# Graph layer with edge-selected attention correction, linear map, residual and normalisation

A Trainium2 kernel in raw Bass, and a series of changes to it. Each change is traced through the code, then its result is given.

The adjacency arrives through a ring of eight buffers and the scalar engine casts it into `adjT`; TensorE then sums neighbours tile by tile, with `x` split into a high and a low fp16 half. Meanwhile the adjacency value of each edge pair is found in two ways: Pool's indirect DMAs look up the first `LOOKED` columns, and a packed bit table, one-hot rows in `hot` and the `look`, `pick` and `select` steps serve the rest. Up to 64 surviving edges go into slots, get attention scores and correct the result, and a general branch handles overflow. A second aggregation (`mix_rows`) and a linear map follow, then the residual and the row normalisation. Each engine runs its own program, and hand-counted semaphores order every hand-over of SBUF and PSUM buffers between them.

## The inputs

The reference program's inputs, by name, type and shape:

~~~text
x: float32 [1354, 512]
adj: float32 [1354, 1354]
L0_gnn_rel_pair_index: int32 [10000, 2]
L0_gnn_Wq: float32 [512, 512]
L0_gnn_bq: float32 [512]
L0_gnn_Wk: float32 [512, 512]
L0_gnn_bk: float32 [512]
L1_gnn_weight: float32 [512, 512]
L1_gnn_bias: float32 [512]
~~~

## The kernel

This version passes the check below. Parts that the changes do not touch are left out, as marked.

~~~python
import numpy as np
import concourse.bass as bass
from concourse import mybir
from contextlib import ExitStack
N = 1354
H = 512
E = 10000
HEADS = 8
DK = H // HEADS
P = 128
T = (N + P - 1) // P
LAST = N - (T - 1) * P
NP = T * P
KF = H // P
EP = 125
EC = E // EP
SLOTS = 64
TOP = 8
LOOKED = 40
LEFT = EC - LOOKED
EB = 4
LOOKS = (LEFT + EB - 1) // EB
HOT_PARTS = 3
WORDS_BEFORE = {2: (2,), 3: (3, 4), 4: (5, 6), 5: (7, 8), 6: (9, 10)}
FOLDS_AFTER = {0: (2,), 2: (3, 4), 3: (5, 6), 4: (7, 8), 5: (9, 10)}
COEFS_AFTER = {1: (2, 3), 2: (3, 5), 3: (5, 7), 4: (7, 9), 5: (9, 11)}
MIDDLE = 6
LOOKS_WITHIN = {T - 4: (0, 1), T - 3: (2, 3), T - 2: (4, 5), T - 1: (6, 7)}
LOOKS_IN_MIX = {2: 8, 4: 9}
SELECTS_IN_SUMS = 6
SELECTS_IN_MIX = {6: (6, 7)}
LOOKED_FIRST = LOOKED - 4
BIAS_ROW = SLOTS - 1
EARLY = 3
SPANS = [(0, 512), (512, 1024), (1024, N)]
UNITS = KF * len(SPANS)
HALF = H // 2
BIASES = 2 * KF
OUTS = 6
STAGES = 3
RING = 8
YS = 4
GW = H + 2
XS = 64.0
WS = 256.0
TINY = float(np.float32(1e-7))
A0 = float(np.float32(np.exp(-1e-7)))
EPS = 1e-5
FAR = 4096.0
GONE = -1e30
def resnorm_graph(nc, x, adj, pairs, pairs_left, bq, bk, w1, b1, adj_t, wq_t, wk_t, adj_diag, out):
    f32, f16, i32 = mybir.dt.float32, mybir.dt.float16, mybir.dt.int32
    i16, u8 = mybir.dt.int16, mybir.dt.uint8
    ALU, ACT, AX = mybir.AluOpType, mybir.ActivationFunctionType, mybir.AxisListType
    width = [P] * (T - 1) + [LAST]
    with ExitStack() as ctx:
        def sb(name, shape, dt=f32):
            return ctx.enter_context(nc.sbuf_tensor(name, shape, dt))
        def sem(name):
            return ctx.enter_context(nc.semaphore(name))
        row_dram = nc.dram_tensor("row_dram", [LEFT * EP], f16, kind="Internal").ap()
        col_dram = nc.dram_tensor("col_dram", [LEFT * EP], u8, kind="Internal").ap()
        sums_dram = nc.dram_tensor("sums_dram", [NP, GW], f32, kind="Internal").ap()
        adjT_dram = nc.dram_tensor("adjT_dram", [NP, NP], f16, kind="Internal").ap()
        live_map = nc.dram_tensor("live_map", [N, N], f32, kind="Internal").ap()
        live_flat = live_map.rearrange("i (j o) -> (i j) o", o=1)
        adj_flat = adj.rearrange("i (j o) -> (i j) o", o=1)
        x_sb = sb("x_sb", [P, T, H])
        xs = sb("xs", [P, 2, T, H], f16)
# ... lines 70 to 143 left out
        def take(n):
            nonlocal at
            at += n
            return raw[:, at - n:at]
        EXTRA = SLOTS + 3
# ... lines 149 to 170 left out
        tr = [ctx.enter_context(nc.psum_tensor(f"tr{i}", [P, 512], f32)) for i in range(3)]
        tr16 = [b[:, :].bitcast(f16) for b in tr]
        acc = [ctx.enter_context(nc.psum_tensor(f"acc{i}", [P, 512], f32)) for i in range(5)]
        WORD, PRE, TOT, MANY, CMP = 0, EC, EC + TOP, EC + 2 * TOP, EC + 2 * TOP + 4
        edges_loaded, left_loaded, w1_loaded, wq_loaded, wk_loaded, bias_loaded = map(sem, ("edges_loaded", "left_loaded", "w1_loaded", "wq_loaded", "wk_loaded", "bias_loaded"))
        x_loaded = [sem(f"x_loaded{i}") for i in range(T)]
        adj_loaded = [sem(f"adj_loaded{i}") for i in range(RING)]
        diag_loaded, counts_stored, idx_ready, edges_looked_up = map(sem, ("diag_loaded", "counts_stored", "idx_ready", "edges_looked_up"))
        last_looked_up = sem("last_looked_up")
        row_stored, col_stored, row_spread, col_spread = map(sem, ("row_stored", "col_stored", "row_spread", "col_spread"))
        adjT_stored = [sem(f"adjT_stored{i}") for i in range(2)]
        y_stored = [sem(f"y_stored{i}") for i in range(YS)]
        pad_zeroed, consts, slot_consts, late_consts, bit_eye_ready = map(sem, ("pad_zeroed", "consts", "slot_consts", "late_consts", "bit_eye_ready"))
        dve_step, pool_step, edges_split = map(sem, ("dve_step", "pool_step", "edges_split"))
        x_hi, x_lo, w1_hi, w1_lo = map(sem, ("x_hi", "x_lo", "w1_hi", "w1_lo"))
        adj_cast, words_done, words_folded, table_ready = map(sem, ("adj_cast", "words_done", "words_folded", "table_ready"))
        hot_ready, looked, picked, selected = map(sem, ("hot_ready", "looked", "picked", "selected"))
        sums_done, coefs_ready = map(sem, ("sums_done", "coefs_ready"))
        y_ready, stats_ready, x1_ready, x1_hi, x1_lo = map(sem, ("y_ready", "stats_ready", "x1_ready", "x1_hi", "x1_lo"))
        mix_done, mix_hi, mix_lo, keys_ready, dots_done = map(sem, ("mix_done", "mix_hi", "mix_lo", "keys_ready", "dots_done"))
        moments_ready, root_ready, slot_moments, slot_root = map(sem, ("moments_ready", "root_ready", "slot_moments", "slot_root"))
        top_ready, top_found, flags_ready, numbered, onehot_ready, compacted = map(sem, ("top_ready", "top_found", "flags_ready", "numbered", "onehot_ready", "compacted"))
        count_ready = sem("count_ready")
        slot_idx_ready, xsub_in, xobj_in, gsub_in = map(sem, ("slot_idx_ready", "xsub_in", "xobj_in", "gsub_in"))
        spread_ready, subs_spread, same_ready = map(sem, ("spread_ready", "subs_spread", "same_ready"))
        xsub_T, xobj_T, xsT_ready, xoT_ready, q_done, k_done = map(sem, ("xsub_T", "xobj_T", "xsT_ready", "xoT_ready", "q_done", "k_done"))
        cols_in, scores_ready, scores_spread = map(sem, ("cols_in", "scores_ready", "scores_spread"))
# ... lines 198 to 207 left out
        def adj_room(t):
            n = t % RING
            if n < STAGES:
                return stage[:, n, :]
            if n < 2 * STAGES:
                return wraw[:, (n - STAGES) * NP:(n - STAGES + 1) * NP]
            return wT[:, :, :, :].rearrange("p n k o -> p (n k o)")[:, (n - 2 * STAGES) * NP:(n - 2 * STAGES + 1) * NP]
        def rows(ap2d, t):
            return ap2d[t * P:t * P + width[t], :]
        KEYS = 1
        KEY_TURNS = 5
        ROWS = KEYS + T * KEY_TURNS
        HEAD_TURNS = 4
        TAIL = 5 + HEADS * HEAD_TURNS
        ROW_TURNS = TAIL + 9
        HALVES = ROWS + T * ROW_TURNS
        MIX = HALVES + 1
        MIX_TURNS = 2
        FINISHED = MIX + KF * MIX_TURNS
        ROW_STEPS = 8 + HEADS * 11 + 3 + 3
        def overflow(eng):
            eng.wait_ge(count_ready, 1)
            return eng.If(eng.value_load(count_i[0:1, 0:1], min_val=0, max_val=E) > SLOTS)
        def general_sp(sp):
# ... lines 232 to 242 left out
            sp.wait_ge(turn, FINISHED)
        def general_pool(pool):
            pool.wait_ge(map_idx_ready, 1)
            pool.wait_ge(map_zeroed, 16 * T)
            for c in range(EC):
                nc.gpsimd.indirect_dma_start(
                    out=live_flat, out_offset=bass.IndirectOffsetOnAxis(ap=ed_idx[0:EP, c:c + 1], axis=0),
                    in_=ones[0:EP, 0:1], in_offset=None, bounds_check=N * N - 1, oob_is_err=False).then_inc(map_marked, 16)
                pool.wait_ge(map_marked, 16 * (c + 1))
            pool.wait_ge(turn, FINISHED)
        def general_pe(pe, base):
            mm = nc.tensor.matmul
# ... lines 255 to 307 left out
        def general_act(act):
            A = nc.scalar
# ... lines 310 to 339 left out
        def general_dve(dve):
            V = nc.vector
# ... lines 342 to 344 left out
            def step(ins):
                nonlocal k
                k += 1
                ins.then_inc(general_step, 1)
                dve.wait_ge(general_step, base + k)
# ... lines 350 to 365 left out
            with dve.Fori(0, T) as t:
# ... lines 367 to 415 left out
                dve.wait_ge(turn, at + TAIL + 8)
                V.tensor_copy(x_sb[:, bass.ds(t, 1), :].rearrange("p o h -> p (o h)"), d_x1).then_inc(turn, 1)
                assert k == ROW_STEPS, k
            with dve.Fori(0, T) as t:
# ... lines 420 to 438 left out
        def out_bank(t):
            return (acc[3], tr[1], acc[2], acc[4], acc[0], acc[1])[t % OUTS]
        def last_bank(half):
            return (out_bank(T - 1), tr[0])[half]
        def sum_bank(i):
            return (acc[0], acc[1], tr[2])[i % 3]
        def mix_bank(u):
            return acc[(2, 4, 0, 1)[u % 4]]
        def y4(t):
            return (y if t % 4 < 2 else xd)[:, t % 2, :]
        def edge_slice(n):
            return slice(n * EB * EP, min((n + 1) * EB, LEFT) * EP)
        @block.sync
        def _(sp):
            sp.dma_start(ed_i[0:EP], pairs.rearrange("(p c) two -> p c two", p=EP)).then_inc(edges_loaded, 16)
            def load_adj(t):
                if t >= RING:
                    sp.wait_ge(adj_cast, t - RING + 1)
                sp.dma_start(adj_room(t), adj_t[t]).then_inc(adj_loaded[t % RING], 16)
            def load_x(t):
                if t == T - 1:
                    sp.wait_ge(pad_zeroed, 1)
                sp.dma_start(x_sb[0:width[t], t, :], rows(x, t)).then_inc(x_loaded[t], 16)
            load_adj(0)
            for t in range(3):
                load_x(t)
            sp.dma_start(left_i, pairs_left).then_inc(left_loaded, 16)
            load_adj(1)
            for t in range(3, T):
                load_x(t)
            for t in range(2, T):
                load_adj(t)
            sp.dma_start(bias_row[:, :], b1.rearrange("(o h) -> o h", o=1)).then_inc(bias_row_loaded, 16)
            for n, b in enumerate((bq, bk)):
                for k in range(KF):
                    sp.dma_start(bias_col[:, n, k:k + 1], b[k * P:(k + 1) * P].rearrange("(p o) -> p o", o=1)).then_inc(bias_loaded, 16)
            sp.wait_ge(adj_cast, T)
            sp.dma_start(w1_raw, w1.rearrange("(k p) o -> p k o", p=P)).then_inc(w1_loaded, 16)
            sp.wait_ge(edges_looked_up, 16 * LOOKED_FIRST)
            for k in range(T):
                if k >= 2:
                    sp.wait_ge(adjT_stored[k % 2], 16 * (k // 2))
                sp.dma_start(adjT_dram[k * P:(k + 1) * P, :], adjT[:, k, :]).then_inc(adjT_stored[k % 2], 16)
            sp.dma_start(wT[:, 0], wq_t.rearrange("(k p) o -> p k o", p=P)).then_inc(wq_loaded, 16)
            sp.dma_start(wT[:, 1], wk_t.rearrange("(k p) o -> p k o", p=P)).then_inc(wk_loaded, 16)
# ... lines 484 to 487 left out
            for t in range(T):
                sp.wait_ge(z_normed, t + 1)
                if t == T - 1:
                    sp.wait_ge(z_half_normed, 1)
                sp.dma_start(rows(out, t), y4(t)[0:width[t]]).then_inc(out_stored[t % 4], 16)
            for b in range(4):
                sp.wait_ge(out_stored[b], 16 * len(range(b, T, 4)))
        @block.gpsimd
        def _(pool):
            nc.gpsimd.memset(x_sb[64:P, T - 1, :], 0.0).then_inc(pad_zeroed, 1)
            pool.wait_ge(pad_zeroed, 1)
            nc.gpsimd.memset(eps[:], EPS).then_inc(consts, 1)
            nc.gpsimd.memset(ones16[:], 1.0).then_inc(pool_step, 1)
            nc.gpsimd.memset(ones[:], 1.0).then_inc(pool_step, 1)
            nc.gpsimd.memset(ident[:], 0.0).then_inc(pool_step, 1)
            pool.wait_ge(pool_step, 3)
            nc.gpsimd.affine_select(out=ident16[:], in_=ones16[:], compare_op=ALU.is_equal, fill=0.0,
                                    base=0, pattern=[[-1, P]], channel_multiplier=1).then_inc(consts, 1)
# ... lines 506 to 508 left out
            nc.gpsimd.iota(row_no[:], pattern=[[P, T]], base=0, channel_multiplier=1,
                           allow_small_or_imprecise_dtypes=True).then_inc(consts, 1)
            nc.gpsimd.affine_select(out=ident[:], in_=ident[:], compare_op=ALU.not_equal, fill=1.0,
                                    base=0, pattern=[[-1, P]], channel_multiplier=1).then_inc(slot_consts, 1)
            nc.gpsimd.affine_select(out=below16[:], in_=ones16[:], compare_op=ALU.is_gt, fill=0.0,
                                    base=0, pattern=[[1, P]], channel_multiplier=-1).then_inc(slot_consts, 1)
            nc.gpsimd.iota(slot_of[:].rearrange("p (a b) -> p a b", a=2), pattern=[[0, 2], [1, SLOTS]], base=0, channel_multiplier=0,
                           allow_small_or_imprecise_dtypes=True).then_inc(slot_consts, 1)
            pool.wait_ge(idx_ready, 1)
            for c in range(LOOKED):
                nc.gpsimd.indirect_dma_start(
                    out=ed_adj[0:EP, c:c + 1], out_offset=None, in_=adj_flat,
                    in_offset=bass.IndirectOffsetOnAxis(ap=ed_idx[0:EP, c:c + 1], axis=0)).then_inc(edges_looked_up if c < LOOKED_FIRST else last_looked_up, 16)
            nc.gpsimd.memset(earlier[:], 1.0).then_inc(late_consts, 1)
            pool.wait_ge(edges_looked_up, 16 * LOOKED_FIRST)
            pool.wait_ge(last_looked_up, 16 * (LOOKED - LOOKED_FIRST))
            for half in range(2):
                pool.wait_ge(late_consts, 1 + half)
                part = earlier[64 * half:64 * half + 64, :]
                nc.gpsimd.affine_select(out=part, in_=part, compare_op=ALU.is_gt, fill=0.0,
                                        base=0, pattern=[[-1, SLOTS]], channel_multiplier=1).then_inc(late_consts, 1)
            pool.wait_ge(late_consts, 3)
            nc.gpsimd.iota(col_no[:], pattern=[[1, NP]], base=0, channel_multiplier=0,
                           allow_small_or_imprecise_dtypes=True).then_inc(late_consts, 1)
            nc.gpsimd.memset(stackL[0:64, :], 1.0).then_inc(ones_laid, 1)
            pool.wait_ge(top_ready, 1)
            for c in range(TOP):
                nc.gpsimd.indirect_dma_start(
                    out=found[0:EP, c:c + 1], out_offset=None, in_=adj_flat,
                    in_offset=bass.IndirectOffsetOnAxis(ap=top_i[0:EP, 3, c:c + 1], axis=0)).then_inc(top_found, 16)
            pool.wait_ge(slot_idx_ready, 1)
            nc.gpsimd.indirect_dma_start(
                out=xobj, out_offset=None, in_=x,
                in_offset=bass.IndirectOffsetOnAxis(ap=slot_i[:, 1:2], axis=0)).then_inc(xobj_in, 16)
            nc.gpsimd.indirect_dma_start(
                out=xsub, out_offset=None, in_=x,
                in_offset=bass.IndirectOffsetOnAxis(ap=slot_i[:, 0:1], axis=0)).then_inc(xsub_in, 16)
            pool.wait_ge(counts_stored, 16)
            for b in range(YS):
                pool.wait_ge(y_stored[b], 16 * len(range(b, T, YS)))
            nc.gpsimd.indirect_dma_start(
                out=gsub, out_offset=None, in_=sums_dram,
                in_offset=bass.IndirectOffsetOnAxis(ap=slot_i[:, 0:1], axis=0)).then_inc(gsub_in, 16)
            pool.wait_ge(ones_laid, 1)
            for b in range(2):
                pool.wait_ge(adjT_stored[b], 16 * len(range(b, T, 2)))
            nc.gpsimd.indirect_dma_start(
                out=stackL[0:BIAS_ROW, :], out_offset=None, in_=adjT_dram,
                in_offset=bass.IndirectOffsetOnAxis(ap=slot_i[0:BIAS_ROW, 0:1], axis=0)).then_inc(cols_in, 16)
            for rows_in in (xsub_in, xobj_in, cols_in, gsub_in):
                pool.wait_ge(rows_in, 16)
            with overflow(pool):
                general_pool(pool)
        @block.scalar
        def _(act):
            def cast_adj(t):
                act.wait_ge(adj_loaded[t % RING], 16 * (t // RING + 1))
                nc.scalar.copy(adjT[:, :, t * P:(t + 1) * P],
                               adj_room(t).rearrange("p (k i) -> p k i", k=T)).then_inc(adj_cast, 1)
            def root(s, floor):
                return nc.scalar.activation(s[:, 10:11], s[:, 7:8], ACT.Sqrt, bias=floor)
            def high_x(t):
                act.wait_ge(x_loaded[t], 16)
                nc.scalar.mul(xs[:, 0, t, :], x_sb[:, t, :], XS).then_inc(x_hi, 1)
            act.dma_start(aii_all, adj_diag).then_inc(diag_loaded, 16)
            act.wait_ge(consts, 1)
# ... lines 575 to 578 left out
            cast_adj(0)
            for t in range(3):
                high_x(t)
            cast_adj(1)
            for t in range(3, T):
                high_x(t)
            act.wait_ge(edges_split, 2)
            act.dma_start(row_dram.rearrange("(c p) -> c p", c=LEFT), row16[:]).then_inc(row_stored, 16)
            act.dma_start(col_dram.rearrange("(c p) -> c p", c=LEFT), col8[:]).then_inc(col_stored, 16)
            cast_adj(2)
            cast_adj(3)
            for i in range(T):
                act.wait_ge(moments_ready, i + 1)
                act.wait_ge(coefs_ready, i + 1)
                root(st[:, i % 2], eps_row[:, i:i + 1]).then_inc(root_ready, 1)
                act.dma_start(sums_dram[i * P:(i + 1) * P, 0:H], y4(i)).then_inc(y_stored[i % YS], 16)
                if i == 1:
                    act.wait_ge(row_stored, 16)
                    act.dma_start(hot[:, :], row_dram.partition_broadcast(P)).then_inc(row_spread, 16)
                    act.wait_ge(col_stored, 16)
                    act.dma_start(cols[:, :], col_dram.partition_broadcast(P)).then_inc(col_spread, 16)
                for t in range(4 + 2 * i, min(6 + 2 * i, T)):
                    cast_adj(t)
                if i == T - 1:
                    act.dma_start(sums_dram.rearrange("(t p) c -> p t c", p=P)[:, :, H:GW], counts[:, :, :]).then_inc(counts_stored, 16)
                act.wait_ge(stats_ready, i + 1)
                nc.scalar.activation(x_sb[:, i, :], y4(i), ACT.Identity, bias=st[:, i % 2, 9:10],
                                     scale=st[:, i % 2, 8:9]).then_inc(x1_ready, 1)
                act.wait_ge(x1_ready, i + 1)
                nc.scalar.mul(x1s[:, 0, i, :], x_sb[:, i, :], XS).then_inc(x1_hi, 1)
            def mix_high(u):
                i, j = SPANS[u // KF]
                act.wait_ge(mix_done, u + 1)
                nc.scalar.mul(mix[:, 0, u % KF, i:j], mix_bank(u)[:, 0:j - i], 1.0 / XS).then_inc(mix_hi, 1)
# ... lines 613 to 626 left out
            last.then_inc(keys_ready, 1)
            act.wait_ge(slot_moments, 1)
            root(st[:, 0], eps[:]).then_inc(slot_root, 1)
            nc.scalar.activation(table_loader[:, 1:2], eps[:], ACT.Exp)
            act.wait_ge(exps_in, 1)
# ... lines 632 to 634 left out
            mix_high(8)
            act.wait_ge(slot_moments, 2)
            root(st[:, 1], eps[:]).then_inc(slot_root, 1)
            mix_high(9)
            act.wait_ge(change_T, 1)
# ... lines 640 to 648 left out
            for t in range(T):
                act.wait_ge(z_moments, t + 1)
                root(st[:, t % 2], eps[:]).then_inc(z_root, 1)
                act.wait_ge(z_stats, t + 1)
                part = y4(t) if t < T - 1 else y4(t)[:, 0:HALF]
                nc.scalar.activation(part, part, ACT.Identity, bias=st[:, t % 2, 9:10],
                                     scale=st[:, t % 2, 8:9]).then_inc(z_normed, 1)
        @block.vector
        def _(dve):
            steps = 0
            def step(ins):
                nonlocal steps
                steps += 1
                ins.then_inc(dve_step, 1)
                dve.wait_ge(dve_step, steps)
            V = nc.vector
# ... lines 665 to 674 left out
            step(V.tensor_tensor(lin, lin, ein, ALU.mult))
            V.tensor_copy(ed_idx[0:EP], lin).then_inc(idx_ready, 1)
            step(V.tensor_tensor(eok, e[:, :, 0], e[:, :, 1], ALU.not_equal))
            step(V.tensor_tensor(eok, eok, ein, ALU.mult))
            step(V.scalar_tensor_tensor(ed_key[0:EP], e[:, :, 0], 2048.0, e[:, :, 1], ALU.mult, ALU.add))
            step(V.scalar_tensor_tensor(ed_key[0:EP], ed_key[0:EP], 1.0, eok, ALU.add, ALU.mult))
            def split_left():
                dve.wait_ge(left_loaded, 16)
                step(V.tensor_copy(left, left_i))
                step(V.tensor_scalar(left_n.bitcast(f32), left, 0.0, float(N), ALU.is_lt, ALU.mult))
                step(V.tensor_tensor(left, left, left_n.bitcast(f32), ALU.add))
                step(V.tensor_copy(left_n, left))
                step(V.tensor_scalar(left_n, left_n, P - 1, None, ALU.bitwise_and))
                V.tensor_copy(row16[:], left_n[:, :, 0]).then_inc(edges_split, 1)
                V.tensor_copy(col8[:], left_n[:, :, 1]).then_inc(edges_split, 1)
            def edge_bits():
                whole, block_no = ed_n[0:EP, LOOKED:EC], ed_block[0:EP, LOOKED:EC]
                step(V.tensor_copy(whole, e[:, LOOKED:EC, 1]))
                step(V.tensor_scalar(block_no, whole, 7, 15, ALU.logical_shift_right, ALU.bitwise_and))
                step(V.tensor_scalar(block_no, block_no, 127, 1 << 23, ALU.add, ALU.mult))
                step(V.tensor_copy(ed_bit[0:EP, LOOKED:EC], block_no.bitcast(f32)))
            def split_x(t):
                dve.wait_ge(x_hi, t + 1)
                V.scalar_tensor_tensor(xs[:, 1, t, :], x_sb[:, t, :], XS, xs[:, 0, t, :],
                                       ALU.mult, ALU.subtract).then_inc(x_lo, 1)
            def fold(i):
                bank, new = tr[i % 2], fold_in[:, i % 2, :]
                dve.wait_ge(words_done, i + 1)
                V.scalar_tensor_tensor(counts[:, i, 0:1], bank[:, P:P + 1], XS, two_c0[:, i:i + 1], ALU.mult, ALU.add).then_inc(dve_step, 1)
                (V.scalar_tensor_tensor(folded[:] if i == 0 else new, ident16[:], diag_bit[:, i:i + 1], bank[:, 0:P], ALU.mult, ALU.add)
                 ).then_inc(words_folded, 1)
                if i:
                    dve.wait_ge(words_folded, i + 1)
                    V.tensor_tensor(folded[:], folded[:], new, ALU.bitwise_or).then_inc(dve_step, 1)
                nonlocal steps
                steps += 2 if i else 1
            def coefs(first, last):
                dve.wait_ge(dve_step, steps)
                col = slice(first, last)
                step(V.reciprocal(gain[:, col], counts[:, col, 0]))
                step(V.tensor_tensor(inv[:, col], gain[:, col], neg_c0[:, col], ALU.mult))
                step(V.tensor_scalar(inv[:, col], inv[:, col], 1.0, None, ALU.add))
                V.scalar_tensor_tensor(eps_row[:, col], inv[:, col], EPS, inv[:, col], ALU.mult, ALU.mult).then_inc(coefs_ready, last - first)
            def moments(s, v):
                step(V.bn_stats(s[:, 0:6], v))
                return V.bn_aggr(s[:, 6:8], s[:, 0:6])
            def scale_shift(s):
                step(V.reciprocal(s[:, 8:9], s[:, 10:11]))
                return V.tensor_scalar(s[:, 9:10], s[:, 6:7], -1.0, s[:, 8:9], ALU.mult, ALU.mult)
            def hot_part(n):
                a, b = LEFT * EP * n // HOT_PARTS, LEFT * EP * (n + 1) // HOT_PARTS
                dve.wait_ge(row_spread, 16)
                V.tensor_scalar(hot[:, a:b], hot[:, a:b], row_no[:, 0:1], None, ALU.is_equal).then_inc(hot_ready, 1)
            def pick(n):
                dve.wait_ge(looked, n + 1)
                dve.wait_ge(col_spread, 16)
                part, bank = edge_slice(n), tr[n % 2]
                V.scalar_tensor_tensor(hot[:, part], cols[:, part], row_no[:, 0:1], bank[:, 0:part.stop - part.start],
                                       ALU.is_equal, ALU.mult).then_inc(picked, 1)
            def mix_low(u):
                i, j = SPANS[u // KF]
                dve.wait_ge(mix_hi, u + 1)
                V.scalar_tensor_tensor(mix[:, 1, u % KF, i:j], mix_bank(u)[:, 0:j - i], 1.0 / XS, mix[:, 0, u % KF, i:j],
                                       ALU.mult, ALU.subtract).then_inc(mix_lo, 1)
# ... lines 739 to 757 left out
            def add_sums(i):
                dve.wait_ge(sums_done, i + 1)
                dve.wait_ge(coefs_ready, i + 1)
                if i >= YS:
                    dve.wait_ge(x1_ready, i - YS + 1)
                    dve.wait_ge(y_stored[i % YS], 16 * (i // YS))
                V.scalar_tensor_tensor(y4(i), sum_bank(i)[:, :], gain[:, i:i + 1], x_sb[:, i, :],
                                       ALU.mult, ALU.add).then_inc(y_ready, 1)
                dve.wait_ge(y_ready, i + 1)
                if i >= 2:
                    dve.wait_ge(x1_ready, i - 1)
                moments(st[:, i % 2], y4(i)).then_inc(moments_ready, 1)
            def scale_shift_of(i):
                dve.wait_ge(root_ready, i + 1)
                scale_shift(st[:, i % 2]).then_inc(stats_ready, 1)
            def low_x1(i):
                dve.wait_ge(x1_hi, i + 1)
                V.scalar_tensor_tensor(x1s[:, 1, i, :], x_sb[:, i, :], XS, x1s[:, 0, i, :],
                                       ALU.mult, ALU.subtract).then_inc(x1_lo, 1)
            for i in range(T):
                add_sums(i)
                for t in FOLDS_AFTER.get(i, ()):
                    fold(t)
                if i in COEFS_AFTER:
                    coefs(*COEFS_AFTER[i])
                if i == T - 1:
                    for n in LOOKS_IN_MIX.values():
                        pick(n)
                if i >= 1 and i < T - 1:
                    low_x1(i - 1)
                scale_shift_of(i)
                if 3 <= i < 3 + HOT_PARTS:
                    hot_part(i - 3)
                if T - 1 in FOLDS_AFTER.get(i, ()):
                    dve.wait_ge(dve_step, steps)
                    V.tensor_copy(table[:], folded[:]).then_inc(table_ready, 1)
                for n in LOOKS_WITHIN.get(i + 1, ()):
                    pick(n)
            low_x1(T - 2)
            low_x1(T - 1)
            V.memset(mix[:, :, :, N:NP], 0.0)
            dve.wait_ge(slot_consts, 3)
            step(V.tensor_copy(slot_no[:, :, :], slot_of[:, :].unsqueeze(2).broadcast_to([P, P, TOP])))
            word, bit, cand, ekey = ed_word[0:EP], ed_bit[0:EP, LOOKED:EC], ed_cand[0:EP], ed_key[0:EP]
            best, ti, got = top_key[0:EP], top_i[0:EP], found[0:EP]
            dve.wait_ge(selected, 1)
            step(V.tensor_copy(word, acc[3][0:EP, WORD:WORD + LEFT]))
            step(V.tensor_tensor(word, word, bit, ALU.bitwise_and))
            step(V.scalar_tensor_tensor(cand[:, LOOKED:EC], word, 0.0, ekey[:, LOOKED:EC], ALU.is_gt, ALU.mult))
            dve.wait_ge(edges_looked_up, 16 * LOOKED_FIRST)
            dve.wait_ge(last_looked_up, 16 * (LOOKED - LOOKED_FIRST))
            step(V.scalar_tensor_tensor(cand[:, 0:LOOKED], ed_adj[0:EP], 1.0, ekey[:, 0:LOOKED], ALU.is_equal, ALU.mult))
            step(V.max(best, cand))
            step(V.tensor_copy(ti[:, 0], best))
            step(V.tensor_scalar(ti[:, 1], ti[:, 0], 11, None, ALU.logical_shift_right))
            step(V.tensor_scalar(ti[:, 2], ti[:, 0], 2047, None, ALU.bitwise_and))
            V.tensor_copy(top3[0:EP, :, 0], ti[:, 1]).then_inc(dve_step, 1)
# ... lines 815 to 844 left out
            step(V.scalar_tensor_tensor(total[:], acc[3][:, MANY:MANY + 1], 2.0 * SLOTS, seen[:, TOP - 1:TOP], ALU.mult, ALU.add))
            V.tensor_scalar(count_i[:], total[:], float(E), None, ALU.min).then_inc(count_ready, 1)
            step(V.tensor_scalar(fits, total[:], float(SLOTS), None, ALU.is_le))
            sub, key, valid = slot[:, 3:4], slot[:, 4:5], slot[:, 2:3]
# ... lines 849 to 972 left out
            def finish_stats(t):
                dve.wait_ge(z_root, t + 1)
                scale_shift(st[:, t % 2]).then_inc(z_stats, 1)
            for t in range(T - 1):
                dve.wait_ge(out_done, t + 1)
                if t >= 4:
                    dve.wait_ge(out_stored[t % 4], 16 * (t // 4))
                V.scalar_tensor_tensor(y4(t), out_bank(t)[:, :], 1.0 / WS, x_sb[:, t, :], ALU.mult, ALU.add).then_inc(z_ready, 1)
                dve.wait_ge(z_ready, t + 1)
                if t >= 2:
                    dve.wait_ge(z_normed, t - 1)
                moments(st[:, t % 2], y4(t)).then_inc(z_moments, 1)
                if t >= 1:
                    finish_stats(t - 1)
# ... lines 987 to 1000 left out
            step(ins)
            V.bn_aggr(st[:, t % 2, 6:8], last_st[:, 0:12]).then_inc(z_moments, 1)
            finish_stats(t)
            dve.wait_ge(z_stats, T)
            V.tensor_scalar(part, part, st[:, t % 2, 8:9], st[:, t % 2, 9:10], ALU.mult, ALU.add).then_inc(z_half_normed, 1)
        @block.tensor
        def _(pe):
            mm = nc.tensor.matmul
            def keep_warm(n):
                for _ in range(n):
                    mm(tr[2][:, 0:P], ones16[:], ones16[:], start=True, stop=True)
            def words(t):
                pe.wait_ge(adj_cast, t + 1)
                if t >= 2:
                    pe.wait_ge(words_folded, t - 1)
                for k in range(T):
                    last = mm(tr[t % 2][:, 0:P + 1], adjT[:, k, t * P:(t + 1) * P], bit_eye[:, k, :], start=(k == 0), stop=(k == T - 1))
                last.then_inc(words_done, 1)
            def sum_neighbours(i, ks):
                for k in ks:
                    if i == 0:
                        pe.wait_ge(x_lo, k + 1)
                    for half in range(2):
                        last = mm(sum_bank(i)[:, :], adjT[0:width[k], k, i * P:(i + 1) * P], xs[0:width[k], half, k, :],
                                  start=(k == 0 and half == 0), stop=(k == T - 1 and half == 1))
                    if k == T - 1:
                        last.then_inc(sums_done, 1)
            def look(n):
                part = edge_slice(n)
                if n == 0:
                    pe.wait_ge(words_folded, T)
                    pe.wait_ge(table_ready, 1)
                pe.wait_ge(hot_ready, -(-part.stop * HOT_PARTS // (LEFT * EP)))
                if n >= 2:
                    pe.wait_ge(picked, n - 1)
                mm(tr[n % 2][:, 0:part.stop - part.start], table[:], hot[:, part], start=True, stop=True).then_inc(looked, 1)
            def select(n):
                pe.wait_ge(picked, n + 1)
                for c in range(n * EB, min((n + 1) * EB, LEFT)):
                    last = mm(acc[3][0:EP, WORD + c:WORD + c + 1], hot[:, c * EP:(c + 1) * EP], ones16[:, 0:1], start=True, stop=True)
                if n == LOOKS - 1:
                    last.then_inc(selected, 1)
            pe.wait_ge(consts, 4 + T)
            keep_warm(40)
            pe.wait_ge(bit_eye_ready, T)
            words(0)
            sum_neighbours(0, range(0, 3))
            words(1)
# ... lines 1049 to 1054 left out
            sum_neighbours(1, range(9, T))
            for i in range(2, T):
                for t in WORDS_BEFORE.get(i, ()):
                    words(t)
                if i >= 3:
                    pe.wait_ge(y_ready, i - 2)
                sum_neighbours(i, range(MIDDLE))
                for n in LOOKS_WITHIN.get(i, ()):
                    look(n)
                if i == T - 1:
                    for n in range(SELECTS_IN_SUMS):
                        select(n)
                sum_neighbours(i, range(MIDDLE, T))
            def mix_rows(first, last):
                for n in range(first, last):
                    u, k = divmod(n, T)
                    i, j = SPANS[u // KF]
                    f = u % KF
                    if k == 0 and 2 <= u < 4:
                        pe.wait_ge(y_ready, T - 3 + u)
                    elif k == 0 and u >= 4:
                        pe.wait_ge(mix_lo, u - 3)
                    if u == 0:
                        pe.wait_ge(x1_lo, k + 1)
                    for half in range(2):
                        ins = mm(mix_bank(u)[:, 0:j - i], x1s[0:width[k], half, k, f * P:(f + 1) * P], adjT[0:width[k], k, i:j],
                                 start=(k == 0 and half == 0), stop=(k == T - 1 and half == 1))
                    if k == T - 1:
                        ins.then_inc(mix_done, 1)
            for n in range(9):
                mix_rows(n, n + 1)
                if n in LOOKS_IN_MIX:
                    look(LOOKS_IN_MIX[n])
                for m in SELECTS_IN_MIX.get(n, ()):
                    select(m)
            select(8)
            select(9)
            mix_rows(11, 13)
            mix_rows(13, 20)
            mix_rows(9, 11)
            mix_rows(20, 54)
            pe.wait_ge(flags_ready, 1)
            mm(acc[3][:, PRE:PRE + TOP], below16[0:EP, :], flag[0:EP, :], start=True, stop=True)
            mm(acc[3][:, MANY:MANY + 1], ones16[0:EP, :], many16[0:EP, :], start=True, stop=True)
            mm(acc[3][:, TOT:TOT + TOP], ones16[0:EP, :], flag[0:EP, :], start=True, stop=True).then_inc(numbered, 1)
            mix_rows(54, 61)
            pe.wait_ge(onehot_ready, 1)
# ... lines 1102 to 1105 left out
            pe.wait_ge(spread_ready, 1)
            mm(tr[0][:, 0:192], ones[0:64, :], spread[0:64, 0:192], start=True, stop=True).then_inc(subs_spread, 1)
            mix_rows(66, 73)
            pe.wait_ge(xobj_in, 16)
# ... lines 1110 to 1118 left out
            def project(bank, n, rows_T):
                for o in range(KF):
                    for k in range(KF):
                        last = mm(bank[:, o * SLOTS:(o + 1) * SLOTS], wT[:, n, k, o * P:(o + 1) * P],
                                  rows_T[:, k * SLOTS:(k + 1) * SLOTS], start=(k == 0), stop=(k == KF - 1))
                return last
# ... lines 1125 to 1136 left out
            pe.wait_ge(scores_ready, 1)
            mm(tr[1][:, :], ones[0:64, :], spread[0:64, :], start=True, stop=True).then_inc(scores_spread, 1)
            mm(tr[2][:, HEADS:HEADS + 1], same[0:64, :], small[0:64, 3:4], start=True, stop=True).then_inc(live_done, 1)
            mix_rows(85, 98)
            pe.wait_ge(shares_ready, 1)
            mm(tr[2][:, :], vsame[0:64, :], xobj[0:64, :], start=True, stop=True).then_inc(mixed, 1)
            mix_rows(98, 112)
            pe.wait_ge(change_ready, 1)
# ... lines 1145 to 1156 left out
            def base(bank, t, columns):
                for k in range(KF):
                    for n, (a, b) in enumerate(((0, 0), (0, 1), (1, 0))):
                        last = mm(bank, mix[:, a, k, t * P:(t + 1) * P], whl[:, b, k, columns], start=(k == 0 and n == 0), stop=False)
                return last
            def correct(bank, t, columns):
                if t == 0:
                    pe.wait_ge(cols_in, 16)
                    pe.wait_ge(low_ready, 1)
                    pe.wait_ge(right_hi, 2)
                    pe.wait_ge(right_lo, 2)
                    pe.wait_ge(biased, 16)
                for half in range(2):
                    last = mm(bank, stackL[:, t * P:(t + 1) * P], stackR[:, half, columns], start=False, stop=(half == 1))
                last.then_inc(out_done, 1)
# ... lines 1172 to 1190 left out
_INS = ['x', 'adj', 'L0_gnn_rel_pair_index', 'pairs_left', 'L0_gnn_bq', 'L0_gnn_bk', 'L1_gnn_weight', 'L1_gnn_bias', 'adj_T', 'L0_gnn_Wq_T', 'L0_gnn_Wk_T', 'adj_diag']
def lay_out(inputs):
    laid = dict(inputs)
    adj = np.asarray(inputs["adj"])
    padded = np.zeros((NP, NP), adj.dtype)
    padded[:N, :N] = adj
    laid["adj_T"] = padded.reshape(T, P, T, P).transpose(0, 3, 2, 1).reshape(T, P, NP)
    pairs = np.asarray(inputs["L0_gnn_rel_pair_index"])
    laid["pairs_left"] = pairs.reshape(EP, EC, 2)[:, LOOKED:].transpose(1, 0, 2)
    laid["adj_diag"] = np.diagonal(padded).reshape(T, P).T
    for name in ("L0_gnn_Wq", "L0_gnn_Wk"):
        laid[name + "_T"] = np.asarray(inputs[name]).T
    return laid
def kernel(**inputs):
# ... lines 1205 to 1211 left out
    for name in _INS:
        a = _np.ascontiguousarray(inputs[name])
        arrays[f"in_{name}"] = a
        args.append(nc.dram_tensor(f"in_{name}", a.shape, _mybir.dt.from_np(a.dtype), kind="ExternalInput").ap())
    args.append(nc.dram_tensor("out_0", (N, H), _mybir.dt.float32, kind="ExternalOutput").ap())
# ... lines 1217 to 1220 left out
~~~

## The check

Each version is built for the chip and then run in the instruction-level simulator with its race detector on. The run must end, and the outputs must be finite and agree with the reference within bounds. A version can fail by a data race (a PSUM bank conflict among them), a semaphore race, a deadlock, NaN or inf, wrong values, a read of memory that it has not written, or a refusal by the build. The simulator fills memory that was never written with NaN and refuses most reads of bytes that still belong to an earlier tile.

## Change 1, to the kernel above

~~~diff
--- before.py
+++ after.py
@@ -176,7 +176,6 @@
         x_loaded = [sem(f"x_loaded{i}") for i in range(T)]
         adj_loaded = [sem(f"adj_loaded{i}") for i in range(RING)]
         diag_loaded, counts_stored, idx_ready, edges_looked_up = map(sem, ("diag_loaded", "counts_stored", "idx_ready", "edges_looked_up"))
-        last_looked_up = sem("last_looked_up")
         row_stored, col_stored, row_spread, col_spread = map(sem, ("row_stored", "col_stored", "row_spread", "col_spread"))
         adjT_stored = [sem(f"adjT_stored{i}") for i in range(2)]
         y_stored = [sem(f"y_stored{i}") for i in range(YS)]
@@ -468,13 +467,19 @@
                 load_x(t)
             for t in range(2, T):
                 load_adj(t)
+            sp.wait_ge(edges_split, 2)
+            sp.dma_start(row_dram.rearrange("(c p) -> c p", c=LEFT), row16[:]).then_inc(row_stored, 16)
+            sp.dma_start(col_dram.rearrange("(c p) -> c p", c=LEFT), col8[:]).then_inc(col_stored, 16)
+            sp.wait_ge(row_stored, 16)
+            sp.dma_start(hot[:, :], row_dram.partition_broadcast(P)).then_inc(row_spread, 16)
+            sp.wait_ge(col_stored, 16)
+            sp.dma_start(cols[:, :], col_dram.partition_broadcast(P)).then_inc(col_spread, 16)
             sp.dma_start(bias_row[:, :], b1.rearrange("(o h) -> o h", o=1)).then_inc(bias_row_loaded, 16)
             for n, b in enumerate((bq, bk)):
                 for k in range(KF):
                     sp.dma_start(bias_col[:, n, k:k + 1], b[k * P:(k + 1) * P].rearrange("(p o) -> p o", o=1)).then_inc(bias_loaded, 16)
             sp.wait_ge(adj_cast, T)
             sp.dma_start(w1_raw, w1.rearrange("(k p) o -> p k o", p=P)).then_inc(w1_loaded, 16)
-            sp.wait_ge(edges_looked_up, 16 * LOOKED_FIRST)
             for k in range(T):
                 if k >= 2:
                     sp.wait_ge(adjT_stored[k % 2], 16 * (k // 2))
@@ -518,10 +523,9 @@
             for c in range(LOOKED):
                 nc.gpsimd.indirect_dma_start(
                     out=ed_adj[0:EP, c:c + 1], out_offset=None, in_=adj_flat,
-                    in_offset=bass.IndirectOffsetOnAxis(ap=ed_idx[0:EP, c:c + 1], axis=0)).then_inc(edges_looked_up if c < LOOKED_FIRST else last_looked_up, 16)
+                    in_offset=bass.IndirectOffsetOnAxis(ap=ed_idx[0:EP, c:c + 1], axis=0)).then_inc(edges_looked_up, 16)
             nc.gpsimd.memset(earlier[:], 1.0).then_inc(late_consts, 1)
-            pool.wait_ge(edges_looked_up, 16 * LOOKED_FIRST)
-            pool.wait_ge(last_looked_up, 16 * (LOOKED - LOOKED_FIRST))
+            pool.wait_ge(edges_looked_up, 16 * LOOKED)
             for half in range(2):
                 pool.wait_ge(late_consts, 1 + half)
                 part = earlier[64 * half:64 * half + 64, :]
@@ -582,9 +586,6 @@
             cast_adj(1)
             for t in range(3, T):
                 high_x(t)
-            act.wait_ge(edges_split, 2)
-            act.dma_start(row_dram.rearrange("(c p) -> c p", c=LEFT), row16[:]).then_inc(row_stored, 16)
-            act.dma_start(col_dram.rearrange("(c p) -> c p", c=LEFT), col8[:]).then_inc(col_stored, 16)
             cast_adj(2)
             cast_adj(3)
             for i in range(T):
@@ -592,11 +593,6 @@
                 act.wait_ge(coefs_ready, i + 1)
                 root(st[:, i % 2], eps_row[:, i:i + 1]).then_inc(root_ready, 1)
                 act.dma_start(sums_dram[i * P:(i + 1) * P, 0:H], y4(i)).then_inc(y_stored[i % YS], 16)
-                if i == 1:
-                    act.wait_ge(row_stored, 16)
-                    act.dma_start(hot[:, :], row_dram.partition_broadcast(P)).then_inc(row_spread, 16)
-                    act.wait_ge(col_stored, 16)
-                    act.dma_start(cols[:, :], col_dram.partition_broadcast(P)).then_inc(col_spread, 16)
                 for t in range(4 + 2 * i, min(6 + 2 * i, T)):
                     cast_adj(t)
                 if i == T - 1:
@@ -804,8 +800,7 @@
             step(V.tensor_copy(word, acc[3][0:EP, WORD:WORD + LEFT]))
             step(V.tensor_tensor(word, word, bit, ALU.bitwise_and))
             step(V.scalar_tensor_tensor(cand[:, LOOKED:EC], word, 0.0, ekey[:, LOOKED:EC], ALU.is_gt, ALU.mult))
-            dve.wait_ge(edges_looked_up, 16 * LOOKED_FIRST)
-            dve.wait_ge(last_looked_up, 16 * (LOOKED - LOOKED_FIRST))
+            dve.wait_ge(edges_looked_up, 16 * LOOKED)
             step(V.scalar_tensor_tensor(cand[:, 0:LOOKED], ed_adj[0:EP], 1.0, ekey[:, 0:LOOKED], ALU.is_equal, ALU.mult))
             step(V.max(best, cand))
             step(V.tensor_copy(ti[:, 0], best))
~~~

The change moves the stores of `row16` and `col8` and the broadcasts into `hot` and `cols` from the scalar queue to the sync queue, counts all lookups on `edges_looked_up`, and drops SP's wait on it. Two things are to be checked: whether the bytes of `hot` and `cols` are free when the broadcasts may land, and whether `edges_split` reaches 2 without work SP issues only after that wait.

`hot_part` rewrites `hot` behind `dve.wait_ge(row_spread, 16)`, `look` reads it behind `hot_ready`, and `pick` overwrites it and reads `cols` behind `looked` and `dve.wait_ge(col_spread, 16)`. `row_spread` and `col_spread` each receive one increment of 16, now from SP, so each wait covers a whole broadcast. The broadcasts wait for `row_stored` and `col_stored`, so they read finished stores. These users all follow the broadcasts, however early those land.

`split_left` gives `edges_split` its two increments after `dve.wait_ge(left_loaded, 16)`, and SP issues that load before `load_adj(1)`. SP's new wait stands behind `load_adj(10)`, which needs `adj_cast` 3. In the kernel above ACT issued `cast_adj(2)`, the third cast, after `act.wait_ge(edges_split, 2)`, so everything SP issued past `load_adj(10)` already followed that count. `edges_split` therefore reaches 2 without it.

The 40 lookups add 640 to `edges_looked_up`, exactly what Pool and DVE wait for. SP's `adjT` stores stay ordered by `sp.wait_ge(adj_cast, T)`.

Verdict: it passes the check.

Result: the version passed the check.

## Change 2, to the kernel above

~~~diff
--- before.py
+++ after.py
@@ -10,13 +10,15 @@
 P = 128
 T = (N + P - 1) // P
 LAST = N - (T - 1) * P
+EVEN = LAST // 16 * 16
+FIRST_BLOCKS = 5
 NP = T * P
 KF = H // P
 EP = 125
 EC = E // EP
 SLOTS = 64
 TOP = 8
-LOOKED = 40
+LOOKED = 44
 LEFT = EC - LOOKED
 EB = 4
 LOOKS = (LEFT + EB - 1) // EB
@@ -26,9 +28,9 @@
 COEFS_AFTER = {1: (2, 3), 2: (3, 5), 3: (5, 7), 4: (7, 9), 5: (9, 11)}
 MIDDLE = 6
 LOOKS_WITHIN = {T - 4: (0, 1), T - 3: (2, 3), T - 2: (4, 5), T - 1: (6, 7)}
-LOOKS_IN_MIX = {2: 8, 4: 9}
+LOOKS_IN_MIX = {2: 8}
 SELECTS_IN_SUMS = 6
-SELECTS_IN_MIX = {6: (6, 7)}
+SELECTS_IN_MIX = {5: (6, 7)}
 LOOKED_FIRST = LOOKED - 4
 BIAS_ROW = SLOTS - 1
 EARLY = 3
@@ -60,6 +62,7 @@
             return ctx.enter_context(nc.semaphore(name))
         row_dram = nc.dram_tensor("row_dram", [LEFT * EP], f16, kind="Internal").ap()
         col_dram = nc.dram_tensor("col_dram", [LEFT * EP], u8, kind="Internal").ap()
+        x1_dram = nc.dram_tensor("x1_dram", [N, H], f32, kind="Internal").ap()
         sums_dram = nc.dram_tensor("sums_dram", [NP, GW], f32, kind="Internal").ap()
         adjT_dram = nc.dram_tensor("adjT_dram", [NP, NP], f16, kind="Internal").ap()
         live_map = nc.dram_tensor("live_map", [N, N], f32, kind="Internal").ap()
~~~

The change raises `LOOKED` from 40 to 44, takes look 9 out of `LOOKS_IN_MIX`, moves selects 6 and 7 one mix step earlier, and adds unused constants and a DRAM tensor. Two things are to be checked: whether every buffer and slice sized by `LEFT` agrees with the new split, and whether `picked` reaches the count that each remaining `select` call waits for.

`LEFT` becomes 36. `row_dram` and `col_dram` hold 36 * 125 = 4500 elements, their stores use `c=LEFT`, and `lay_out` slices `[:, LOOKED:]` into 36 columns. `edge_slice(8)` is 4000 to 4500, and `hot_part` covers 4500 in thirds of 1500. `LOOKED_FIRST` is 40, so the lookups give 640 and 64, as waited for. These sizes agree.

`LOOKS` is now 9. DVE picks 0 to 7 through `LOOKS_WITHIN` and 8 through `LOOKS_IN_MIX`, so `picked` ends at 9. PE still calls `select(8)` and then `select(9)`. The latter has an empty column range, 36 to 36, but it still issues `pe.wait_ge(picked, n + 1)` with the value 10.

PE stands there, ahead of `mix_rows(9, 11)`, whose `n` = 10 ends unit 0 and would raise `mix_done` to 1. ACT's `mix_high` waits for that count, and DVE's `mix_low` waits for `mix_hi`. DVE has no tenth pick to give, so all three engines stay parked.

Verdict: it deadlocks.

Result: the version deadlocked.

~~~text
DeadlockException: Deadlock detected!
simulate(): machine quiescent with 56 timeline(s) still parked — deadlock:
  core 0 I-115: parked on SemWait { wait: SyncWait { sync_type: semaphore, id: 214, ant_name: Some("bias_split"), wait_mode: sem_ge_imm, wait_value: Some(2), wait_reg: None }, receive_overhead_ns: 0 }
  core 0 I-1584: parked on SemWait { wait: SyncWait { sync_type: semaphore, id: 168, ant_name: Some("mix_hi"), wait_mode: sem_ge_imm, wait_value: Some(1), wait_reg: None }, receive_overhead_ns: 7 }
  core 0 I-1586: parked on DeviceAcquire { device: Engine { engine: DVE, component: WAIT_STAGE }, role: OTHER, parts: DeviceParts { mask: 65535, mode: 0 } }
  core 0 I-1588: parked on DeviceAcquire { device: Engine { engine: DVE, component: WAIT_STAGE }, role: OTHER, parts: DeviceParts { mask: 65535, mode: 0 } }
[cut]
~~~

## Change 3, to the kernel above

~~~diff
--- before.py
+++ after.py
@@ -188,7 +188,7 @@
         sums_done, coefs_ready = map(sem, ("sums_done", "coefs_ready"))
         y_ready, stats_ready, x1_ready, x1_hi, x1_lo = map(sem, ("y_ready", "stats_ready", "x1_ready", "x1_hi", "x1_lo"))
         mix_done, mix_hi, mix_lo, keys_ready, dots_done = map(sem, ("mix_done", "mix_hi", "mix_lo", "keys_ready", "dots_done"))
-        moments_ready, root_ready, slot_moments, slot_root = map(sem, ("moments_ready", "root_ready", "slot_moments", "slot_root"))
+        mean_ready, squares_ready, root_ready, slot_moments, slot_root = map(sem, ("mean_ready", "squares_ready", "root_ready", "slot_moments", "slot_root"))
         top_ready, top_found, flags_ready, numbered, onehot_ready, compacted = map(sem, ("top_ready", "top_found", "flags_ready", "numbered", "onehot_ready", "compacted"))
         count_ready = sem("count_ready")
         slot_idx_ready, xsub_in, xobj_in, gsub_in = map(sem, ("slot_idx_ready", "xsub_in", "xobj_in", "gsub_in"))
@@ -588,9 +588,12 @@
             cast_adj(2)
             cast_adj(3)
             for i in range(T):
-                act.wait_ge(moments_ready, i + 1)
+                s = st[:, i % 2]
+                act.wait_ge(mean_ready, i + 1)
+                nc.scalar.activation(x1s[:, 0, i, :], y4(i), ACT.Square, bias=s[:, 6:7], accum_out=s[:, 7:8]).then_inc(squares_ready, 1)
                 act.wait_ge(coefs_ready, i + 1)
-                root(st[:, i % 2], eps_row[:, i:i + 1]).then_inc(root_ready, 1)
+                act.wait_ge(squares_ready, i + 1)
+                nc.scalar.activation(s[:, 10:11], s[:, 7:8], ACT.Sqrt, bias=eps_row[:, i:i + 1], scale=1.0 / H).then_inc(root_ready, 1)
                 act.dma_start(sums_dram[i * P:(i + 1) * P, 0:H], y4(i)).then_inc(y_stored[i % YS], 16)
                 if i == 1:
                     act.wait_ge(row_stored, 16)
@@ -761,15 +764,18 @@
                 if i >= YS:
                     dve.wait_ge(x1_ready, i - YS + 1)
                     dve.wait_ge(y_stored[i % YS], 16 * (i // YS))
-                V.scalar_tensor_tensor(y4(i), sum_bank(i)[:, :], gain[:, i:i + 1], x_sb[:, i, :],
-                                       ALU.mult, ALU.add).then_inc(y_ready, 1)
-                dve.wait_ge(y_ready, i + 1)
                 if i >= 2:
                     dve.wait_ge(x1_ready, i - 1)
-                moments(st[:, i % 2], y4(i)).then_inc(moments_ready, 1)
+                s = st[:, i % 2]
+                V.scalar_tensor_tensor(y4(i), sum_bank(i)[:, :], gain[:, i:i + 1], x_sb[:, i, :],
+                                       ALU.mult, ALU.add, accum_out=s[:, 0:1]).then_inc(y_ready, 1)
+                dve.wait_ge(y_ready, i + 1)
+                V.tensor_scalar(s[:, 6:7], s[:, 0:1], -1.0 / H, None, ALU.mult).then_inc(mean_ready, 1)
             def scale_shift_of(i):
+                s = st[:, i % 2]
                 dve.wait_ge(root_ready, i + 1)
-                scale_shift(st[:, i % 2]).then_inc(stats_ready, 1)
+                step(V.reciprocal(s[:, 8:9], s[:, 10:11]))
+                V.tensor_tensor(s[:, 9:10], s[:, 6:7], s[:, 8:9], ALU.mult).then_inc(stats_ready, 1)
             def low_x1(i):
                 dve.wait_ge(x1_hi, i + 1)
                 V.scalar_tensor_tensor(x1s[:, 1, i, :], x_sb[:, i, :], XS, x1s[:, 0, i, :],
~~~

The change replaces `moments` in the sums loop with a row sum from DVE's `accum_out` and a `Square` pass on the scalar engine that writes `x1s`. Two things are to be checked: whether `accum_out` leaves exactly this tile's sums in `s[:, 0:1]` and `s[:, 7:8]`, and whether the bytes of `x1s[:, 0, i, :]` are free when `Square` writes them.

DVE's `scalar_tensor_tensor` forms all 512 columns of `y4(i)` and writes their row sum to `s[:, 0:1]`; `dve.wait_ge(y_ready, i + 1)` precedes its scaling by `-1.0 / H` into `s[:, 6:7]`. After `mean_ready`, `Square` with that bias leaves the summed squared deviations in `s[:, 7:8]`. The Trainium skill's "ScalarE activation tables" page says the accumulator adds the fp32 results, so fp16 rounding of the output does not enter. `Sqrt` waits for `squares_ready` and scales by `1.0 / H`. The slot's user of trip `i - 2` is finished, because `x1_ready` `i - 1` is now awaited before the first write. Each sum belongs to its own tile.

`x1s[:, 0, i, :]` already took ACT's `nc.scalar.mul` in the same trip. Its readers follow that `mul`: `low_x1` waits for `x1_hi` and `mix_rows` for `x1_lo`. The wait for `squares_ready` puts `Square` before the `mul`, which overwrites all 512 columns. The scratch squares are gone before any of these reads.

Verdict: it passes the check.

Result: the version passed the check.
